# A change to a kernel

A Trainium2 kernel in raw Bass. Each change is traced through the code before it is run; then its result is given, and at the end why.

## The inputs

The reference program's inputs, by name, type and shape:

~~~text
x: float32 [2, 1024, 288]
cond_1152: float32 [2, 288]
L0_cond_P: float32 [288, 64]
L0_cond_W: float32 [2016, 288]
L0_cond_b: float32 [2016]
L1_cond_w_mod: float32 [288, 1728]
L1_cond_b_mod: float32 [1728]
L1_cond_w_qkv: float32 [288, 864]
L1_cond_b_qkv: float32 [864]
L1_cond_g_q: float32 [18]
L1_cond_g_k: float32 [18]
L1_cond_w_proj: float32 [288, 288]
L1_cond_b_proj: float32 [288]
L1_cond_w1: float32 [288, 1152]
L1_cond_b1: float32 [1152]
L1_cond_w2: float32 [1152, 288]
L1_cond_b2: float32 [288]
~~~

## The kernel

This version passes the check below. Parts that the changes do not touch are left out, as marked.

~~~python
from contextlib import ExitStack
import numpy as np
import concourse.bass as bass
from concourse import mybir
F32 = mybir.dt.float32
F16 = mybir.dt.float16
ALU = mybir.AluOpType
ACT = mybir.ActivationFunctionType
AX = mybir.AxisListType
B, T, H = 2, 1024, 288
D = 64
NH, HD = 16, 18
MLP = 4 * H
P128 = 128
TILES = T // P128
NT = B * TILES
KC = 96
NC = H // KC
HG = 4
GROUPS = B * NH // HG
GW = HG * HD
PARTS = 3
ROWS = 64
HP = HG // 2
PV_LAG = 2
EPS = 1e-6
SCORE_BOUND = 60.0
BLK = 8
LAG = 9
SQUARINGS = 8
TAYLOR = 6
ROUNDS = SQUARINGS + TAYLOR
FF = MLP // P128
CH = 256
REM = H - 2 * P128
BIAS = slice(PARTS * REM, PARTS * REM + 2)
REM_ROWS = BIAS.stop
W_SCALE = 64.0
# ... lines 39 to 62 stand in the diff
    at = [[] for _ in range(D + LAG)]
    first = 13
    for n in range(4 * NC):
        at[first + n].append(("angles", n))
    at[31].append(("lower", 0))
    at[33].append(("skew", 0))
    at[35].append(("term", 0))
    for n in range(TAYLOR):
        at[36 + 2 * n].append(("product", n))
        if n + 1 < TAYLOR - 1:
            at[37 + 2 * n].append(("term", n + 1))
    for n in range(TAYLOR, ROUNDS):
        at[48 + 3 * (n - TAYLOR)].append(("product", n))
    rest = [("z0", n) for n in range(NT // 2 * NC)] + [("mod", n) for n in range(4 * NC)]
    late = [("modT", n) for n in range(4)]
    cost = {"product": 2}
    for it in range(5, D + LAG - 1):
# ... lines 80 to 82 left out
        while rest and sum(cost.get(kind, 1) for kind, _ in at[it]) < room:
# ... lines 84 to 88 left out
def build(nc, x, x_t, cond_t, P, P_t, W_fold, b_fold, w_mod, b_mod_cols, b_mod, w_qkv, b_qkv, g_q, g_k,
          w_proj, b_proj, w1, b1_cols, w2, b2, out):
    with ExitStack() as ctx:
        def sb(name, shape, dt=F32):
            return ctx.enter_context(nc.sbuf_tensor(name, shape, dt))
        def sem(name):
            return ctx.enter_context(nc.semaphore(name))
        ps = ctx.enter_context(nc.psum_tensor("ps", [P128, 8, 512], F32))
        ident = sb("ident", [P128, P128])
        ident16 = sb("ident16", [P128, P128], F16)
        neg_half = sb("neg_half", [P128, 1])
        x_sb = sb("x_sb", [P128, NT, H])
        o_tok = sb("o_tok", [P128, GROUPS, TILES, GW])
# ... lines 102 to 129 left out
        prob = arena1[:, :].rearrange("p (s q) -> p s q", s=8)
# ... lines 131 to 135 left out
        qk_op = arena2[:, 0:4096].bitcast(F16).rearrange("p (s a h t) -> p s a h t", s=2, a=2, h=HP)
        qk_split = arena2[:, 4096:6144].bitcast(F16).rearrange("p (t a h r) -> p t a h r", t=TILES, a=2, h=HG)
# ... lines 138 to 159 left out
        w1_sb = qk_mem[:, 0:3 * MLP].rearrange("p (c n) -> p c n", c=3)
        w2_sb = qk_mem[:, half_qk:half_qk + FF * H].rearrange("p (m n) -> p m n", m=FF)
        w1_h = arena2[:, 6144:7872].bitcast(F16).rearrange("p (c n) -> p c n", c=3)
        w1_l = arena2[:, 7872:9024].bitcast(F16).rearrange("p (c n) -> p c n", c=2)
# ... lines 164 to 167 left out
        v_op = sb("v_op", [P128, 2, TILES, HG, 32])
        o_acc = sb("o_acc", [P128, T])
        den_inv = sb("den_inv", [P128, TILES, HG])
        q_factor = sb("q_factor", [P128, 1])
# ... lines 172 to 241 left out
        xT_head = [qk_mem[0:KC, 4352:4352 + NC * T].rearrange("p (c t) -> p c t", c=NC),
                   v_all[0:KC, :, :, :, :].rearrange("p g t h d -> p (g t h d)")[:, 0:NC * T].rearrange("p (c t) -> p c t", c=NC)]
# ... lines 244 to 246 left out
        w1_loaded, w2_loaded = sem("w1_loaded"), sem("w2_loaded")
# ... lines 248 to 258 left out
        v_ready, vsb_ready, foldb_ready, vparts_ready = sem("v_ready"), sem("vsb_ready"), sem("foldb_ready"), sem("vparts_ready")
        lowT_psum, lowT_ready, skew_psum, skew_ready = sem("lowT_psum"), sem("lowT_ready"), sem("skew_psum"), sem("skew_ready")
        xp_ready, x_ready, k_psum, k_ready = sem("xp_ready"), sem("x_ready"), sem("k_psum"), sem("k_ready")
# ... lines 262 to 267 stand in the diff
        gate_ready, wsum_ready, wscale, wcen_ready, rows_ready = (
            sem("gate_ready"), sem("wsum_ready"), sem("wscale"), sem("wcen_ready"), sem("rows_ready"))
        zslot_ready, xkept, qkv_psum, v_kept = sem("zslot_ready"), sem("xkept"), sem("qkv_psum"), sem("v_kept")
# ... lines 271 to 273 left out
        sq_ready, ssq_ready, kg_ready, hsd_ready, hrstd_ready, qkn_ready = (
            sem("sq_ready"), sem("ssq_ready"), sem("kg_ready"), sem("hsd_ready"), sem("hrstd_ready"), sem("qkn_ready"))
        split_h, split_ready = sem("split_h"), sem("split_ready")
        t_psum, op_ready, s_ready, exp_done, pv_done = sem("t_psum"), sem("op_ready"), sem("s_ready"), sem("exp_done"), sem("pv_done")
        vop_set, vop_ready, oacc_ready, oT_psum, den_ready, o_ready = (
            sem("vop_set"), sem("vop_ready"), sem("oacc_ready"), sem("oT_psum"), sem("den_ready"), sem("o_ready"))
        g_step, flag_ready, row_in, row_turned, row_ops_ready, row_q_ready = (
            sem("g_step"), sem("flag_ready"), sem("row_in"), sem("row_turned"), sem("row_ops_ready"), sem("row_q_ready"))
        row_s, row_max_ready, row_shift_ready, row_exp, row_pt_psum, row_pt_ready, row_o, row_rcp_ready, row_done = (
            sem("row_s"), sem("row_max_ready"), sem("row_shift_ready"), sem("row_exp"), sem("row_pt_psum"), sem("row_pt_ready"),
            sem("row_o"), sem("row_rcp_ready"), sem("row_done"))
# ... lines 285 to 298 left out
        def wait(eng, s, value):
            if not isinstance(value, int) or value > 0:
                eng.wait_ge(s, value)
        def pairs_of(body):
            half = CHUNKS // B
# ... lines 304 to 315 left out
        def where(eng, shifted, body):
            eng.wait_ge(flag_ready, 2)
            ok = eng.value_load(unshifted_ok[0:1, 0:1], min_val=0, max_val=1)
            with eng.If(ok < 1 if shifted else ok > 0):
                body()
        def where_shifted(eng, body):
            where(eng, True, body)
# ... lines 323 to 328 left out
        ROW_TILES = B * NH * TILES
        @block.sync
        def _(sp):
# ... lines 332 to 362 left out
            low = slice(REM, 2 * REM)
            sp.dma_start(wqkv_high[low, 2, :], wrem_low[low, :]).then_inc(rem_moved, 16)
            sp.dma_start(wqkv_high[BIAS.start + 1:BIAS.stop, 2, :], wrem_low[BIAS.start:BIAS.start + 1, :]).then_inc(rem_moved, 16)
            for r in range(2):
                sp.wait_ge(modrow_ready, r + 1)
                for b in range(B):
                    at = (64, 32)[r] + b
# ... lines 370 to 385 left out
        def _(pool):
# ... lines 387 to 503 left out
            def low_part(n, j):
                low = slice(2 * REM, 3 * REM)
# ... lines 506 to 542 left out
            def c_inputs(n, j, b):
                t = n - TILES * b
                wait(pool, oT2_psum, n - 1)
                pool.tensor_copy(o_row[:, j, :].rearrange("p (g f) -> p g f", g=4),
                                 o_tok[:, 4 * b:4 * b + 4, bass.ds(t, 1), :].rearrange("p g t f -> p g (t f)")).then_inc(orow_ready, 1)
                wait(pool, x2_ready, n - 1)
                pool.tensor_tensor(x_gb[:, j, :], x_sb[:, bass.ds(n, 1), :].rearrange("p t f -> p (t f)"),
                                   gate_bias[:, 0, b, :], ALU.add).then_inc(xgb_ready, 1)
            def c_low(n, j):
                low = slice(2 * REM, 3 * REM)
                pool.wait_ge(oT2_ready, n + 1)
                wait(pool, proj_ready, n - 1)
                for rows, cs in ((P128, slice(0, 2)), (PARTS * REM, slice(2, 3))):
                    pool.tensor_copy(oT2_h[0:rows, j, cs, :], oT2[0:rows, j, cs, :]).then_inc(ocast_ready, 1)
                pool.wait_ge(ocast_ready, 2 * n + 2)
                pool.tensor_tensor(oT2_l[:, j, :, :], oT2[:, j, 0:2, :], oT2_h[:, j, 0:2, :], ALU.subtract).then_inc(olow_step, 1)
                pool.wait_ge(olow_step, n + 1)
                pool.tensor_tensor(oT2_h[low, j, 2, :], oT2[low, j, 2, :], oT2_h[low, j, 2, :], ALU.subtract).then_inc(olow_ready, 1)
# ... lines 561 to 565 left out
                pool.tensor_tensor(rstd[:, j:j + 1], var_eps[:, j:j + 1], neg_half[:, 0:1], ALU.pow).then_inc(rstd2_ready, 1)
            def c_out_residual(c_no, n, j, b):
# ... lines 568 to 581 stand in the diff
                if b_next is not None:
                    for j in range(2):
# ... lines 584 to 593 left out
        def _(act):
# ... lines 595 to 657 left out
            def modulate(n, j, b):
                act.wait_ge(xT_psum, n + 1)
                wait(act, low_ready, n - 1)
                for c in range(3):
                    rows = P128 if c < 2 else PARTS * REM
                    ins = act.activation(xT[0:rows, j, c, :], ps[0:rows, 1, P128 * c:P128 * c + P128], ACT.Identity,
                                         scale=mod_cols[0:rows, 1, c, b:b + 1], bias=mod_cols[0:rows, 0, c, b:b + 1])
                ins.then_inc(xT_ready, 1)
            def cast(n, j):
# ... lines 667 to 669 left out
                act.activation(xT_h[0:PARTS * REM, j, 2, :], xT[0:PARTS * REM, j, 2, :], ACT.Copy).then_inc(cast_ready, 1)
            act.wait_ge(z0_ready, NT // 2)
# ... lines 672 to 679 left out
            def step_a(n, j, batch):
# ... lines 681 to 683 left out
                wait(act, ssq_ready, n)
# ... lines 685 to 688 left out
                wait(act, hrstd_ready, n)
                act.activation(head_sd, head_ssq, ACT.Sqrt, bias=eps_head[:, :]).then_inc(hsd_ready, 1)
                act.wait_ge(qkv_psum, 3 * n + 3)
                t = n - TILES * batch[0]
                act.activation(v_all[:, 4 * batch[0]:4 * batch[0] + 4, bass.ds(t, 1), :, :].rearrange("p g t h d -> p g (t h d)"),
                               ps[:, 4 + 3 * j, 0:H].rearrange("p (g f) -> p g f", g=4), ACT.Copy, scale=1.0 / W_SCALE).then_inc(v_kept, 1)
                if batch[2] is not None:
# ... lines 696 to 715 stand in the diff
                               bias=row_shift, accum_out=row_den).then_inc(row_exp, 1)
            where_shifted(act, lambda: head_rows(act, lambda g, h, m: None, row_tile_act))
            def c_turn_o(n, j, first=False):
                banks = (C_FIRST_BANKS if first else C_BANKS)[j]
                act.wait_ge(oT2_psum, n + 1)
                wait(act, olow_ready, n - 1)
                for rows, cs in ((P128, slice(0, 2)), (PARTS * REM, slice(2, 3))):
                    ins = act.activation(oT2[0:rows, j, cs, :], ps[0:rows, banks[0], P128 * cs.start:P128 * cs.stop]
                                         .rearrange("p (c k) -> p c k", k=P128), ACT.Copy)
                ins.then_inc(oT2_ready, 1)
            def c_turn_x(n, j, b, first=False):
                banks = (C_FIRST_BANKS if first else C_BANKS)[j]
                act.wait_ge(xT2_psum, n + 1)
                for c in range(3):
                    rows = P128 if c < 2 else PARTS * REM
                    ins = act.activation(xn2T[0:rows, c, P128 * j:P128 * j + P128], ps[0:rows, banks[2], P128 * c:P128 * c + P128],
                                         ACT.Identity, scale=mod_cols[0:rows, 3, c, b:b + 1], bias=mod_cols[0:rows, 2, c, b:b + 1])
                ins.then_inc(xT2_ready, 1)
# ... lines 734 to 737 left out
            def chunk_c(c_no, n0, b, b_next):
                for m in range(FF):
                    act.wait_ge(h_psum, FF * c_no + m + 1)
                    act.activation(hid[:, m, :], ps[:, 3 + m % 3, 0:CH], ACT.Gelu_apprx_tanh,
                                   scale=1.0 / W_SCALE, bias=b1_sb[:, m:m + 1]).then_inc(h_ready, 1)
# ... lines 743 to 751 left out
        def _(pe):
# ... lines 753 to 780 left out
            def angles(n):
# ... lines 782 to 785 left out
                for g in range(4):
                    at = 512 * g + P128 * part
# ... lines 788 to 791 left out
            def head_z0(n):
# ... lines 793 to 798 left out
                for j in range(2):
                    at = P128 * (2 * q % TILES + j)
# ... lines 801 to 821 left out
            def expm_term(n, squaring):
                to, j = 3 + (n + 1) % 2, TAYLOR - n
# ... lines 824 to 836 left out
            def expm_product(n):
                to, j = 3 + (n + 1) % 2, TAYLOR - n
# ... lines 839 to 860 left out
            def modulation(n):
                r, half, c = n // (2 * NC), n // NC % 2, n % NC
# ... lines 863 to 912 left out
            def rotate(n, j, b):
                pe.wait_ge(zslot_ready, n + 1)
                wait(pe, xrot_ready, n)
                pe.matmul(ps[:, 0, 0:H], z_slot[halves(j), :], Y[halves(j), b, :], start=True, stop=True,
                          tile_position=(D * j, 0)).then_inc(rot_ready, 1)
            def turn(n):
                pe.wait_ge(xn_ready, n + 1)
                wait(pe, xT_ready, n)
                for c in range(2):
                    pe.transpose(ps[:, 1, P128 * c:P128 * c + P128], xn[:, P128 * c:P128 * c + P128], ident[:, :])
                for g in range(PARTS):
                    mm = pe.matmul(ps[REM * g:REM * g + REM, 1, 2 * P128:3 * P128], xn[:, 2 * P128:H], ident[:, :],
                                   start=True, stop=True, tile_position=(0, REM * g))
                mm.then_inc(xT_psum, 1)
            def qkv(n, j, a):
                to, cols = ps[:, 2 + 3 * j + a, 0:H], slice(H * a, H * a + H)
                for c in range(2):
# ... lines 930 to 944 stand in the diff
            turn(0)
            rotate(2, 0, 0)
# ... lines 947 to 949 left out
            def step_a(n, j, batch):
                pe.wait_ge(low_ready, n + 1)
                wait(pe, qkn_ready, 2 * n - 2)
                wait(pe, v_kept, n - 1)
# ... lines 954 to 956 left out
                    rotate(n + 3, 1 - j, batch[3])
                if batch[2] is not None:
# ... lines 959 to 1038 stand in the diff
                    for t in range(TILES):
                        mm = pe.transpose(ps[0:HD, 2 * a + t // 4, P128 * (t % 4):P128 * (t % 4) + P128], row_qk[:, a, t, :], ident[:, :])
                mm.then_inc(row_turned, 1)
            def row_tile_pe(g, h, t, n):
# ... lines 1043 to 1047 left out
                for kt in range(TILES):
                    mm = pe.transpose(ps[:, 6 + kt // 4, P128 * (kt % 4):P128 * (kt % 4) + P128], row_p[:, P128 * kt:P128 * kt + P128], ident[:, :])
                mm.then_inc(row_pt_psum, 1)
                pe.wait_ge(row_pt_ready, n + 1)
                for kt in range(TILES):
# ... lines 1053 to 1059 stand in the diff
                banks = (C_FIRST_BANKS if first else C_BANKS)[j]
                pe.wait_ge(orow_ready, n + 1)
                if not first:
                    wait(pe, oT2_ready, n)
                for c in range(2):
                    pe.transpose(ps[:, banks[0], P128 * c:P128 * c + P128], o_row[:, j, P128 * c:P128 * c + P128], ident[:, :])
                for g in range(PARTS):
                    mm = pe.matmul(ps[REM * g:REM * g + REM, banks[0], 2 * P128:3 * P128], o_row[:, j, 2 * P128:H], ident[:, :],
                                   start=True, stop=True, tile_position=(0, REM * g))
                mm.then_inc(oT2_psum, 1)
            def c_project(n, j, first=False):
                banks = (C_FIRST_BANKS if first else C_BANKS)[j]
                pe.wait_ge(olow_ready, n + 1)
                if not first:
                    wait(pe, xT2_ready, n - j)
                to = ps[:, banks[1], 0:H]
# ... lines 1076 to 1078 left out
                pe.matmul(to, oT2_h[0:PARTS * REM, j, 2, :], wp_h[0:PARTS * REM, 2, :], start=False, stop=True).then_inc(proj_ready, 1)
# ... lines 1080 to 1090 left out
            def c_up(c_no, n0, m):
# ... lines 1092 to 1094 left out
                to, cols = ps[:, 3 + m % 3, 0:CH], slice(P128 * m, P128 * m + P128)
                for c in range(2):
                    for i, (w, xs) in enumerate(((w1_h, xn2_h), (w1_h, xn2_l), (w1_l, xn2_h))):
                        pe.matmul(to, w[:, c, cols], xs[:, c, :], start=(c == i == 0), stop=False)
                pe.matmul(to, w1_h[0:PARTS * REM, 2, cols], xn2_h[0:PARTS * REM, 2, :], start=False, stop=True).then_inc(h_psum, 1)
            def c_down(c_no, j, ms):
                if ms.start == 0:
                    wait(pe, gated2_ready[j], c_no)
                tokens = slice(P128 * j, P128 * j + P128)
# ... lines 1104 to 1111 left out
            pe.wait_ge(wproj_split, 2)
            for step in (c_turn_o, c_project):
                for j in range(2):
# ... lines 1115 to 1121 stand in the diff
                    if b_next is not None:
                        if m == 0:
                            c_turn_o(n0 + 2, 0)
# ... lines 1125 to 1139 left out
        def _(dve):
            Z, M, N = ps[:, 0, :], ps[:, 1, :], ps[:, 2, :]
            def silu_of_cond():
                dve.wait_ge(silu_step, 3)
                dve.reciprocal(ex[:, :, :], ex[:, :, :]).then_inc(silu_step, 1)
                dve.wait_ge(silu_step, 4)
                dve.tensor_tensor(silu[:, :, 0:B], ex[:, :, :], cond_sb[:, :, :], ALU.mult).then_inc(silu_ready, 1)
# ... lines 1147 to 1164 left out
            def m_step(k):
# ... lines 1166 to 1168 left out
                at, r_at = k // BLK % 2, D + k // BLK
# ... lines 1170 to 1191 left out
            def modulation_columns():
                dve.wait_ge(modT_psum, 2)
                chunks = ((P128, slice(0, 2)), (PARTS * REM, slice(2, 3)))
                for s, (bank, row) in enumerate(((5, 0), (5, 32), (5, 96), (6, 0))):
                    for rows, cs in chunks:
                        src = ps[0:rows, bank, 0:3 * P128].rearrange("p (c q) -> p c q", c=3)[:, cs, row:row + B]
# ... lines 1198 to 1203 left out
            for it in range(D + LAG):
# ... lines 1205 to 1210 left out
                for kind, n in EXTRAS[it - 1] if it > 0 else ():
                    if kind == "modT" and n == 3:
# ... lines 1213 to 1216 left out
            dve.tensor_tensor_reduce(out=junk[:, :], in0=signs[:, :], in1=eye2[0:D, :], scale=-2.0, scalar=0.0,
                                     op0=ALU.mult, op1=ALU.add, accum_out=sign_of[:, :]).then_inc(sign_ready, 1)
            dve.wait_ge(diagrs_ready, D // BLK)
            dve.wait_ge(sign_ready, 1)
            dve.tensor_scalar(Winv[:, :], Z[0:D, D:2 * D], diag_rs[:, 0:1], sign_of[:, 0:1], ALU.mult, ALU.mult).then_inc(winv_ready, 1)
            def tile_of(n):
                return x_sb[:, bass.ds(n, 1), :].rearrange("p t f -> p (t f)")
# ... lines 1224 to 1230 stand in the diff
                    dve.wait_ge(split_h, 2 * g + 1 + a)
                    dve.tensor_tensor(part[low][:, :, a], src[:, :, a], part[0][:, :, a], ALU.subtract).then_inc(split_ready, 1)
                    dve.tensor_copy(part[high][:, :, a], part[0][:, :, a]).then_inc(split_ready, 1)
            def rotated(n, j, stats_of=None):
# ... lines 1235 to 1237 left out
                wait(dve, xkept, n - 1)
# ... lines 1239 to 1245 left out
            def normalise(n, j, stats_of=None):
                dve.wait_ge(rstd_ready, n + 1)
                wait(dve, xT_psum, n)
                if stats_of is not None:
                    dve.wait_ge(stats_ready, stats_of + 1)
                dve.tensor_scalar(xn[:, :], x_cur[:, j, :], mean_var[:, j, 0:1], rstd[:, j:j + 1], ALU.subtract, ALU.mult).then_inc(xn_ready, 1)
            def square_sums(n):
                dve.wait_ge(sq_ready, n + 1)
                dve.tensor_reduce(head_ssq, qk_sq.rearrange("p a (h d) -> p (a h) d", d=HD), AX.X, ALU.add).then_inc(ssq_ready, 1)
            def head_norms(n, t, j, b):
                dve.wait_ge(hsd_ready, n + 1)
                wait(dve, qkn_ready, 2 * n)
                dve.reciprocal(head_rstd, head_sd).then_inc(hrstd_ready, 1)
                dve.wait_ge(hrstd_ready, n + 1)
                for a, src in enumerate((ps[:, 2 + 3 * j, 0:H], ps[:, 3 + 3 * j, 0:H])):
                    dve.tensor_tensor(qkn[:, 4 * b:4 * b + 4, bass.ds(t, 1), a, :, :].rearrange("p g t h d -> p g (t h) d"),
                                      src.rearrange("p (g h d) -> p g h d", g=4, h=HG),
                                      head_rstd[:, 16 * a:16 * a + 16].rearrange("p (g h) -> p g h", g=4).unsqueeze(3)
                                      .broadcast_to([P128, 4, HG, HD]), ALU.mult).then_inc(qkn_ready, 1)
            dve.wait_ge(rows_ready, 2)
            dve.tensor_tensor(xn[:, :], g_row[:, :], g_row[:, :], ALU.mult).then_inc(g_step, 1)
            dve.wait_ge(g_step, 1)
            dve.tensor_reduce(var_eps[:, 0:1], xn[:, :], AX.X, ALU.max).then_inc(g_step, 1)
            dve.wait_ge(g_step, 2)
            bound = HD * SCORE_BOUND ** 2
            dve.tensor_scalar(unshifted_ok[:, :], var_eps[0:1, 0:1], bound, None, ALU.is_le).then_inc(flag_ready, 1)
# ... lines 1272 to 1282 stand in the diff
            mean_and_variance(1)
            rotated(2, 0)
            normalise(1, 1, 2)
            mean_and_variance(0)
            normalise(2, 0)
            def step_a(n, j, batch):
                after = batch[3] is not None
                if after:
                    rotated(n + 3, 1 - j)
                    dve.wait_ge(stats_ready, n + 4)
# ... lines 1293 to 1299 stand in the diff
                if after:
                    normalise(n + 3, 1 - j)
                if isinstance(n, int) and n == TILES:
# ... lines 1303 to 1331 stand in the diff
                dve.tensor_scalar(wp_h[:, 0:2, :], w_proj_sb[:, 0:2, :], W_SCALE, None, ALU.mult).then_inc(wproj_half, 1)
                dve.wait_ge(wproj_half, 2)
                dve.scalar_tensor_tensor(out=wp_h[low, 2, :], in0=w_proj_sb[low, 2, :], scalar=W_SCALE, in1=wp_h[low, 2, :],
# ... lines 1335 to 1365 stand in the diff
                                    qkn[:, bass.ds(g, 1), :, a, bass.ds(h, 1), :].rearrange("p g t h d -> p (g t) h d")).then_inc(row_in, 1)
                dve.tensor_copy(row_v.unsqueeze(2), v_all[:, bass.ds(g, 1), :, bass.ds(h, 1), :].rearrange("p g t h d -> p (g t) h d")).then_inc(row_in, 1)
                dve.wait_ge(row_turned, m + 1)
                dve.tensor_copy(row_ops, ps[0:HD, 0:4, :].rearrange("p (a s) t -> p a (s t)", a=2)).then_inc(row_ops_ready, 1)
            def row_tile_dve(g, h, t, n):
                dve.wait_ge(row_ops_ready, HG * g + h + 1)
                dve.tensor_copy(row_q, row_ops[:, 0, :].rearrange("p (t q) -> p t q", q=P128)[:, bass.ds(t, 1), :].rearrange("p t q -> p (t q)")).then_inc(row_q_ready, 1)
# ... lines 1373 to 1375 left out
                dve.tensor_scalar(row_shift, row_max, -HD ** -0.5, None, ALU.mult).then_inc(row_shift_ready, 1)
# ... lines 1377 to 1379 left out
                dve.reciprocal(row_rcp, row_den).then_inc(row_rcp_ready, 1)
                dve.wait_ge(row_rcp_ready, n + 1)
                dve.wait_ge(row_o, n + 1)
                dve.tensor_scalar(o_tok[:, bass.ds(g, 1), bass.ds(t, 1), :].rearrange("p g t (h d) -> p (g t h) d", d=HD)[:, bass.ds(h, 1), :]
# ... lines 1384 to 1390 stand in the diff
                dve.wait_ge(proj_ready, n + 1)
                wait(dve, x2_ready, n)
                dve.scalar_tensor_tensor(out=gated, in0=ps[:, banks[1], 0:H], scalar=1.0 / W_SCALE, in1=gate[:, 0, b, :],
                                         op0=ALU.mult, op1=ALU.mult).then_inc(gated_ready, 1)
            def c_add(n, j, uses):
                dve.wait_ge(gated_ready, n + 1)
                dve.wait_ge(xgb_ready, n + 1)
                wait(dve, xgb2_ready[j], uses)
# ... lines 1399 to 1401 left out
            def c_mean_and_variance(n, j):
                dve.wait_ge(stats2_ready, n + 1)
                wait(dve, rstd2_ready, n - 1)
                dve.bn_aggr(mean_var[:, j, :], stats[:, j, :]).then_inc(mv2_ready, 1)
            def c_normalise(n, j):
                dve.wait_ge(rstd2_ready, n + 1)
                wait(dve, xT2_psum, n - 1)
                dve.tensor_scalar(xn_c[:, j, :], x_cur[:, j, :], mean_var[:, j, 0:1], rstd[:, j:j + 1], ALU.subtract, ALU.mult).then_inc(xn2_ready, 1)
            def split_x(n, j):
                dve.wait_ge(xT2_ready, n + 1)
                cols, low = slice(P128 * j, P128 * j + P128), slice(2 * REM, 3 * REM)
                dve.tensor_copy(xn2_h[0:PARTS * REM, 2, cols], xn2T[0:PARTS * REM, 2, cols]).then_inc(xh_ready, 1)
# ... lines 1414 to 1456 left out
    rows, cols = np.triu_indices(D, 1)
# ... lines 1458 to 1463 left out
def rows_of_128(vectors):
    full = vectors[:, :2 * P128].reshape(-1, 2, P128)
    rest = np.tile(vectors[:, 2 * P128:], (1, 4))[:, None, :]
# ... lines 1467 to 1503 left out
~~~

## The check

Each version is built for the chip and then run in the instruction-level simulator with its race detector on. The run must end, and the outputs must be finite and agree with the reference within bounds. A version can fail by a data race, a semaphore race, a deadlock, NaN or inf, wrong values, a read of memory that it has not written, or a refusal by the build. The simulator fills memory that was never written with NaN and refuses most reads of bytes that still belong to an earlier tile.

## Change 1, to the kernel above

~~~diff
--- before.py
+++ after.py
@@ -39,24 +39,11 @@
 CHUNKS = B * T // CH
 SH_MSA, SC_MSA, G_MSA, SH_MLP, SC_MLP, G_MLP = range(6)
 C_BANKS = ((0, 1, 2), (0, 2, 1))
-C_FIRST_BANKS = ((0, 1, 2), (6, 7, 3))
-T_AFTER = {7: 0, 9: 1}
-O_AFTER = 3
-def ring_units():
-    at, pairs = 0, []
-    for v in range(16):
-        units = [("S", 2 * v, at), ("S", 2 * v + 1, at + 1)]
-        at += 2
-        if v == O_AFTER:
-            units.append(("O", 0, at))
-            at += 1
-        if v in T_AFTER:
-            units.append(("T", T_AFTER[v], at))
-            at += 1
-        pairs.append(units)
-    return pairs, -(-at // 3) * 3
-RING_PAIRS, RING_LEN = ring_units()
-RING_AT = {p: (kind, n) for pair in RING_PAIRS for kind, n, p in pair}
+C_FIRST_BANKS = ((0, 1, 2), (4, 5, 3))
+SLOTS = 3
+PV, CHAIN = 6, 7
+O_PIECES = {1: 0, 3: 1}
+T_PIECES = {6: (0, 0), 7: (0, 1), 8: (1, 0), 9: (1, 1)}
 WEIGHT_SUMS = (24, 26, 28)
 WEIGHT_SCALES = (33, 34, 36, 38, 40, 42)
 def head_extras():
@@ -262,6 +249,7 @@
         z0_psum, z0_ready = sem("z0_psum"), sem("z0_ready")
         mod_psum, modrow_ready, modT_psum, modcol_ready = sem("mod_psum"), sem("modrow_ready"), sem("modT_psum"), sem("modcol_ready")
         wscaled, wqkv_split = sem("wscaled"), sem("wqkv_split")
+        w1_scaled, w1_half, w1_split = sem("w1_scaled"), sem("w1_half"), sem("w1_split")
         w_half, w_split, hh_ready, hl_ready, xh_ready, xsplit_ready = (
             sem("w_half"), sem("w_split"), sem("hh_ready"), sem("hl_ready"),
             sem("xh_ready"), sem("xsplit_ready"))
@@ -568,14 +556,34 @@
                 wait(pool, y_ready[j], c_no)
                 pool.tensor_tensor(x_gb2[:, j, :], x_cur[:, j, :],
                                    gate_bias[:, 1, b, :], ALU.add).then_inc(xgb2_ready[j], 1)
-            where(pool, False, lambda: pool.wait_ge(o_ready, GROUPS // 2))
-            where_shifted(pool, lambda: pool.wait_ge(row_done, ROW_TILES))
-            pool.wait_ge(t_psum, HP * GROUPS)
+            def split_up():
+                low, rest = slice(REM, 2 * REM), slice(0, PARTS * REM)
+                pool.wait_ge(w1_loaded, 16 * (1 + PARTS))
+                for c in range(2):
+                    pool.tensor_scalar(w1_sb[:, c, :], w1_sb[:, c, :], W_SCALE, None, ALU.mult).then_inc(w1_scaled, 1)
+                pool.tensor_scalar(w1_sb[rest, 2, :], w1_sb[rest, 2, :], W_SCALE, None, ALU.mult).then_inc(w1_scaled, 1)
+                pool.wait_ge(w1_scaled, 3)
+                for c in range(2):
+                    pool.tensor_copy(w1_h[:, c, :], w1_sb[:, c, :]).then_inc(w1_half, 1)
+                pool.tensor_copy(w1_h[rest, 2, :], w1_sb[rest, 2, :]).then_inc(w1_half, 1)
+                pool.wait_ge(w1_half, 3)
+                for c in range(2):
+                    pool.tensor_tensor(w1_l[:, c, :], w1_sb[:, c, :], w1_h[:, c, :], ALU.subtract).then_inc(w1_split, 1)
+                pool.wait_ge(w1_split, 2)
+                pool.tensor_tensor(w1_h[low, 2, :], w1_sb[low, 2, :], w1_h[low, 2, :], ALU.subtract).then_inc(w1_split, 1)
+                pool.wait_ge(w1_split, 3)
+            def split_up_after_rows():
+                pool.wait_ge(row_done, ROW_TILES)
+                split_up()
+            where(pool, False, split_up)
+            where_shifted(pool, split_up_after_rows)
+            pool.wait_ge(o_ready, GROUPS)
+            pool.wait_ge(t_psum, 2 * HP * GROUPS)
             for j in range(2):
                 c_inputs(j, j, 0)
             for j in range(2):
                 c_low(j, j)
-            pool.wait_ge(o_ready, GROUPS)
+            pool.wait_ge(o_ready, 2 * GROUPS)
             for j in range(2):
                 c_rstd(j, j)
             def chunk_c(c_no, n0, b, b_next):
@@ -696,20 +704,15 @@
                     cast(n + 2, j)
             tiles_of(act, step_a)
             def exp_unit(g, u):
-                act.wait_ge(s_ready, 32 * g + u + 1)
+                n = 32 * g + u
+                slot = 2 * (n % SLOTS)
+                act.wait_ge(s_ready, n + 1)
                 wait(act, pv_done, 16 * g + u // 2 - 3)
-                act.activation(prob[:, u % 8, :], ps[:, 2 * slot_of(u):2 * slot_of(u) + 2, :].rearrange("p a q -> p (a q)"),
+                act.activation(prob[:, u % 8, :], ps[:, slot:slot + 2, :].rearrange("p a q -> p (a q)"),
                                ACT.Exp, scale=HD ** -0.5).then_inc(exp_done, 1)
-            def slot_of(u):
-                return next(p for pair in RING_PAIRS for kind, n, p in pair if (kind, n) == ("S", u)) % 3
-            def group_b(g):
+            for g in range(GROUPS):
                 for u in range(32):
                     exp_unit(g, u)
-            group_b(0)
-            with act.Fori(0, GROUPS // 2 - 1) as i:
-                group_b(2 * i + 1)
-                group_b(2 * i + 2)
-            group_b(GROUPS - 1)
             def row_tile_act(g, h, t, n):
                 act.wait_ge(row_shift_ready, n + 1)
                 act.activation(row_p, ps[:, 4:6, :].rearrange("p a q -> p (a q)"), ACT.Exp, scale=HD ** -0.5,
@@ -930,15 +933,12 @@
                     for i, (xs, w) in enumerate(((xT_h, wqkv_high), (xT_h, wqkv_low), (xT_l, wqkv_high))):
                         pe.matmul(to, xs[:, j, c, :], w[:, c, cols], start=(c == i == 0), stop=False)
                 pe.matmul(to, xT_h[0:REM_ROWS, j, 2, :], wqkv_high[0:REM_ROWS, 2, cols], start=False, stop=True).then_inc(qkv_psum, 1)
-            def bank(slot, a):
-                return ps[:, 2 * slot + a, :]
-            def turn_qk(g_next, h, slot):
+            def turn_qk(g_next, h, a, bank):
                 pe.wait_ge(split_ready, 4 * g_next + 4)
-                for a in range(2):
-                    to = bank(slot, a).bitcast(F16)
-                    for t in range(TILES):
-                        mm = pe.transpose(to[:, P128 * t:P128 * t + P128],
-                                          qk_split[:, t, a, 2 * h:2 * h + 2, :].rearrange("p e r -> p (e r)"), ident16[:, :])
+                to = ps[:, bank, :].bitcast(F16)
+                for t in range(TILES):
+                    mm = pe.transpose(to[:, P128 * t:P128 * t + P128],
+                                      qk_split[:, t, a, 2 * h:2 * h + 2, :].rearrange("p e r -> p (e r)"), ident16[:, :])
                 mm.then_inc(t_psum, 1)
             rotate(0, 0, 0)
             rotate(1, 1, 0)
@@ -959,80 +959,74 @@
                     turn(n + 2)
                 if isinstance(n, int) and n == NT - 1:
                     pe.wait_ge(vop_set, 3)
-                    turn_qk(0, 0, 0)
+                    for a in range(2):
+                        turn_qk(0, 0, a, a)
                 qkv(n, j, 2)
             tiles_of(pe, step_a)
-            def slot_free(g, p, before, after):
-                back = (p - 3) % RING_LEN
-                while back not in RING_AT or back < p and (
-                        RING_AT[back][0] == "O" and not before or RING_AT[back][0] == "T" and not after):
-                    back = (back - 3) % RING_LEN
-                kind, n = RING_AT[back]
-                of = g if back < p else g - 1
-                if kind == "S":
-                    wait(pe, exp_done, 32 * of + n + 1)
-                elif kind == "T":
-                    wait(pe, op_ready, HP * of + HP + n + 1)
-                else:
-                    wait(pe, o_ready, of)
-            def scores(g, u, par, slot):
-                kt, a, h = u // 4, u // 2 % 2, u % 2
+            def scores(g, u):
+                a, kt, h = u // 16, u // 2 % TILES, u % 2
+                n = 32 * g + u
+                if n == 2:
+                    pe.wait_ge(qkn_ready, 2 * NT)
+                    pe.wait_ge(v_kept, NT)
+                wait(pe, exp_done, n - SLOTS + 1)
                 if u < 2:
-                    pe.wait_ge(op_ready, HP * g + h + 1)
+                    pe.wait_ge(op_ready, 2 * HP * g + 2 * h + 2)
                 for e in range(2):
                     rows = slice(ROWS * e, ROWS * e + ROWS)
-                    mm = pe.matmul(bank(slot, e), qk_op[rows, 1 - par, 1, h, P128 * kt:P128 * kt + P128],
-                                   qk_op[rows, 1 - par, 0, h, 512 * a:512 * a + 512], start=True, stop=True,
+                    mm = pe.matmul(ps[:, 2 * (n % SLOTS) + e, :], qk_op[rows, 1 - g % 2, 1, h, P128 * kt:P128 * kt + P128],
+                                   qk_op[rows, 1 - g % 2, 0, h, 512 * a:512 * a + 512], start=True, stop=True,
                                    tile_position=(ROWS * e, 0))
                 mm.then_inc(s_ready, 1)
-            def weigh_v(g, w, par):
-                kt, a = w // 2, w % 2
+            def weigh_v(g, w):
+                a, kt = w // TILES, w % TILES
                 pe.wait_ge(exp_done, 32 * g + 2 * w + 2)
-                if w < 2:
-                    pe.wait_ge(vop_ready, g + 1)
-                    wait(pe, oacc_ready, 2 * g + a - 1)
+                if kt == 0:
+                    if a == 0:
+                        pe.wait_ge(vop_ready, g + 1)
+                    wait(pe, oacc_ready, 2 * g + a)
                 for h in range(HG):
-                    mm = pe.matmul(ps[32 * h:32 * h + 32, 6 + a, :], v_op[:, par, kt, h, :],
+                    mm = pe.matmul(ps[32 * h:32 * h + 32, PV, :], v_op[:, g % 2, kt, h, :],
                                    prob[:, (2 * w + h // 2) % 8, 512 * (h % 2):512 * (h % 2) + 512], start=(kt == 0), stop=(kt == TILES - 1),
                                    tile_position=(0, 32 * h))
                 mm.then_inc(pv_done, 1)
-            def turn_o(g, slot):
-                pe.wait_ge(oacc_ready, 2 * g + 2)
-                for t in range(TILES):
-                    mm = pe.transpose(bank(slot, t // 4)[:, P128 * (t % 4):P128 * (t % 4) + P128], o_acc[:, P128 * t:P128 * t + P128],
+            def turn_o(g, i):
+                pe.wait_ge(oacc_ready, 2 * g + 1 + i)
+                for t in range(4 * i, 4 * i + 4):
+                    mm = pe.transpose(ps[:, CHAIN, P128 * (t % 4):P128 * (t % 4) + P128], o_acc[:, P128 * t:P128 * t + P128],
                                       ident[:, :])
                 mm.then_inc(oT_psum, 1)
-            def group_b(g, par, before, after):
+            pe.wait_ge(qkn_ready, 2 * NT - 2)
+            for a in range(2):
+                turn_qk(0, 1, a, 2 + a)
+            for g in range(GROUPS):
                 for v in range(16):
-                    for kind, n, p in RING_PAIRS[v]:
-                        if kind == "S":
-                            slot_free(g, p, before, after)
-                            if not before and n == 2:
-                                pe.wait_ge(qkn_ready, 2 * NT)
-                                pe.wait_ge(v_kept, NT)
-                            scores(g, n, par, p % 3)
-                        elif kind == "T" and after:
-                            slot_free(g, p, before, after)
-                            turn_qk(g + 1, n, p % 3)
-                        elif kind == "O" and before:
-                            slot_free(g, p, before, after)
-                            turn_o(g - 1, p % 3)
-                        if kind == "S" and n % 2 == 1:
-                            if v >= PV_LAG:
-                                weigh_v(g, v - PV_LAG, par)
-                            elif before:
-                                weigh_v(g - 1, 16 - PV_LAG + v, 1 - par)
-            pe.wait_ge(qkn_ready, 2 * NT - 2)
-            turn_qk(0, 1, 1)
-            group_b(0, 0, False, True)
-            with pe.Fori(0, GROUPS // 2 - 1) as i:
-                group_b(2 * i + 1, 1, True, True)
-                group_b(2 * i + 2, 0, True, True)
-            group_b(GROUPS - 1, 1, True, False)
+                    scores(g, 2 * v)
+                    scores(g, 2 * v + 1)
+                    if v >= PV_LAG:
+                        weigh_v(g, v - PV_LAG)
+                    elif g > 0:
+                        weigh_v(g - 1, 16 - PV_LAG + v)
+                    if g > 0 and v in O_PIECES:
+                        i = O_PIECES[v]
+                        if i == 0:
+                            wait(pe, op_ready, 2 * HP * (g + 1))
+                        else:
+                            pe.wait_ge(o_ready, 2 * g - 1)
+                        turn_o(g - 1, i)
+                    if g + 1 < GROUPS and v in T_PIECES:
+                        h, a = T_PIECES[v]
+                        if h == a == 0:
+                            wait(pe, o_ready, 2 * g)
+                        else:
+                            pe.wait_ge(op_ready, 2 * HP * (g + 1) + 2 * h + a)
+                        turn_qk(g + 1, h, a, CHAIN)
             for w in range(16 - PV_LAG, 16):
-                weigh_v(GROUPS - 1, w, 1)
+                weigh_v(GROUPS - 1, w)
+            for i in range(2):
+                wait(pe, o_ready, 2 * GROUPS - 2 + i)
+                turn_o(GROUPS - 1, i)
             pe.wait_ge(exp_done, 32 * GROUPS)
-            turn_o(GROUPS - 1, 2)
             def row_head_pe(g, h, m):
                 pe.wait_ge(row_in, 3 * m + 3)
                 for a in range(2):
@@ -1053,7 +1047,7 @@
                     mm = pe.matmul(ps[:, 0, 0:HD], row_pT[:, P128 * kt:P128 * kt + P128], row_v[:, kt, :], start=(kt == 0), stop=(kt == TILES - 1))
                 mm.then_inc(row_o, 1)
             def row_attention():
-                pe.wait_ge(o_ready, GROUPS)
+                pe.wait_ge(o_ready, 2 * GROUPS)
                 head_rows(pe, row_head_pe, row_tile_pe)
             where_shifted(pe, row_attention)
             def c_turn_o(n, j, first=False):
@@ -1115,7 +1109,8 @@
                     step(j, j, True)
             for j in range(2):
                 c_turn_x(j, j, True)
-            pe.wait_ge(w_split, 6)
+            pe.wait_ge(w1_split, 3)
+            pe.wait_ge(w_split, 3)
             def chunk_c(c_no, n0, b, b_next):
                 for m in range(FF):
                     c_up(c_no, n0, m)
@@ -1224,7 +1219,7 @@
             def split_qk(g):
                 src = qkn[:, bass.ds(g, 1), :, :, :, :].rearrange("p g t a h d -> p (g t) a h d")
                 part = [qk_split[:, :, :, :, HD * r:HD * r + HD] for r in range(PARTS)]
-                wait(dve, t_psum, HP * g)
+                wait(dve, t_psum, 2 * HP * g)
                 for a in range(2):
                     dve.tensor_copy(part[0][:, :, a], src[:, :, a]).then_inc(split_h, 1)
                 for a, low, high in ((0, 2, 1), (1, 1, 2)):
@@ -1272,11 +1267,13 @@
             dve.tensor_scalar(q_factor[:, :], var_eps[:, 0:1], bound, None, ALU.is_le).then_inc(flag_ready, 1)
             dve.wait_ge(flag_ready, 2)
             dve.wait_ge(x_loaded, 16 * B)
-            def read_operands(g, par, h, slot):
-                dve.wait_ge(t_psum, HP * g + h + 1)
-                dve.tensor_scalar(qk_op[:, 1 - par, 0, h, :], ps[:, 2 * slot, :].bitcast(F16), q_factor[:, :], None, ALU.mult)
-                ins = dve.tensor_copy(qk_op[:, 1 - par, 1, h, :], ps[:, 2 * slot + 1, :].bitcast(F16))
-                ins.then_inc(op_ready, 1)
+            def read_operands(g, h, a, bank):
+                dve.wait_ge(t_psum, 2 * HP * g + 2 * h + a + 1)
+                src = ps[:, bank, :].bitcast(F16)
+                if a == 0:
+                    dve.tensor_scalar(qk_op[:, 1 - g % 2, 0, h, :], src, q_factor[:, :], None, ALU.mult).then_inc(op_ready, 1)
+                else:
+                    dve.tensor_copy(qk_op[:, 1 - g % 2, 1, h, :], src).then_inc(op_ready, 1)
             rotated(0, 0)
             rotated(1, 1, 0)
             normalise(0, 0, 1)
@@ -1293,7 +1290,8 @@
                 square_sums(n)
                 if isinstance(n, int) and n == NT - 1:
                     for h in range(HP):
-                        read_operands(0, 0, h, h)
+                        for a in range(2):
+                            read_operands(0, h, a, 2 * h + a)
                 if after:
                     mean_and_variance(1 - j)
                 head_norms(n, n - TILES * batch[0], j, batch[0])
@@ -1303,29 +1301,38 @@
                     dve.wait_ge(kg_ready, TILES)
                     split_qk(0)
             tiles_of(dve, step_a)
-            def read_output(g):
-                for a in range(2):
-                    dve.wait_ge(pv_done, 16 * g + 15 + a)
-                    dve.tensor_copy(o_acc[:, 512 * a:512 * a + 512], ps[:, 6 + a, :]).then_inc(oacc_ready, 1)
-            def divide_output(g, slot):
-                dve.wait_ge(oT_psum, g + 1)
-                src = ps[:, 2 * slot:2 * slot + 2, :].rearrange("p a (t h d) -> p (a t) h d", h=HG, d=32)
-                dve.reciprocal(den_inv[:, :, :].unsqueeze(3), src[:, :, :, HD:HD + 1]).then_inc(den_ready, 1)
-                dve.wait_ge(den_ready, g + 1)
-                dve.tensor_tensor(o_tok[:, bass.ds(g, 1), :, :].rearrange("p g t (h d) -> p (g t) h d", d=HD), src[:, :, :, 0:HD],
-                                  den_inv[:, :, :].unsqueeze(3).broadcast_to([P128, TILES, HG, HD]), ALU.mult).then_inc(o_ready, 1)
-            units = [(kind, n, p % 3) for pair in RING_PAIRS for kind, n, p in pair if kind != "S"]
-            def group_b(g, par, before, after):
-                if before:
-                    read_output(g - 1)
-                for kind, n, slot in units:
-                    if kind == "T" and after:
-                        if n == 0:
-                            split_qk(g + 1)
-                        read_operands(g + 1, 1 - par, n, slot)
-                    if kind == "O" and before:
-                        divide_output(g - 1, slot)
-            def split_weights():
+            def read_output(g, a):
+                dve.wait_ge(pv_done, 16 * g + 8 * a + 8)
+                wait(dve, oT_psum, 2 * g + a - 1)
+                dve.tensor_copy(o_acc[:, 512 * a:512 * a + 512], ps[:, PV, :]).then_inc(oacc_ready, 1)
+            def divide_output(g, i):
+                dve.wait_ge(oT_psum, 2 * g + 1 + i)
+                src = ps[:, CHAIN, :].rearrange("p (t h d) -> p t h d", h=HG, d=32)
+                half = slice(4 * i, 4 * i + 4)
+                dve.reciprocal(den_inv[:, half, :].unsqueeze(3), src[:, :, :, HD:HD + 1]).then_inc(den_ready, 1)
+                dve.wait_ge(den_ready, 2 * g + 1 + i)
+                dve.tensor_tensor(o_tok[:, g:g + 1, half, :].rearrange("p g t (h d) -> p (g t) h d", d=HD), src[:, :, :, 0:HD],
+                                  den_inv[:, half, :].unsqueeze(3).broadcast_to([P128, 4, HG, HD]), ALU.mult).then_inc(o_ready, 1)
+            def group_b(g):
+                if g > 0:
+                    read_output(g - 1, 1)
+                    divide_output(g - 1, 0)
+                if g + 1 < GROUPS:
+                    split_qk(g + 1)
+                if g > 0:
+                    divide_output(g - 1, 1)
+                if g + 1 < GROUPS:
+                    for h, a in ((0, 0), (0, 1), (1, 0)):
+                        read_operands(g + 1, h, a, CHAIN)
+                if g == 0:
+                    split_proj()
+                if g + 1 == GROUPS:
+                    dve.wait_ge(vop_ready, GROUPS)
+                    where(dve, False, split_down)
+                read_output(g, 0)
+                if g + 1 < GROUPS:
+                    read_operands(g + 1, 1, 1, CHAIN)
+            def split_proj():
                 low = slice(REM, 2 * REM)
                 dve.wait_ge(proj_loaded, 16 * (2 + PARTS))
                 dve.tensor_scalar(wp_h[0:PARTS * REM, 2, :], w_proj_sb[0:PARTS * REM, 2, :], W_SCALE, None, ALU.mult).then_inc(wproj_half, 1)
@@ -1335,31 +1342,19 @@
                                          op0=ALU.mult, op1=ALU.subtract).then_inc(wproj_split, 1)
                 dve.scalar_tensor_tensor(out=wp_l, in0=w_proj_sb[:, 0:2, :], scalar=W_SCALE, in1=wp_h[:, 0:2, :],
                                          op0=ALU.mult, op1=ALU.subtract).then_inc(wproj_split, 1)
-                dve.wait_ge(w1_loaded, 16 * (1 + PARTS))
-                dve.tensor_scalar(w1_h[0:PARTS * REM, 2, :], w1_sb[0:PARTS * REM, 2, :], W_SCALE, None, ALU.mult).then_inc(w_half, 1)
-                dve.tensor_scalar(w1_h[:, 0:2, :], w1_sb[:, 0:2, :], W_SCALE, None, ALU.mult).then_inc(w_half, 1)
-                dve.wait_ge(w_half, 2)
-                dve.scalar_tensor_tensor(out=w1_h[low, 2, :], in0=w1_sb[low, 2, :], scalar=W_SCALE, in1=w1_h[low, 2, :],
-                                         op0=ALU.mult, op1=ALU.subtract).then_inc(w_split, 1)
-                for c in range(2):
-                    dve.scalar_tensor_tensor(out=w1_l[:, c, :], in0=w1_sb[:, c, :], scalar=W_SCALE, in1=w1_h[:, c, :],
-                                             op0=ALU.mult, op1=ALU.subtract).then_inc(w_split, 1)
+            def split_down():
                 dve.wait_ge(w2_loaded, 16)
                 dve.tensor_scalar(w2_h, w2_sb, W_SCALE, None, ALU.mult).then_inc(w_half, 1)
-                dve.wait_ge(w_half, 3)
+                dve.wait_ge(w_half, 1)
                 for ms in (slice(0, 3), slice(3, 6), slice(6, 9)):
                     dve.scalar_tensor_tensor(out=w2_l[:, ms, :], in0=w2_sb[:, ms, :], scalar=W_SCALE, in1=w2_h[:, ms, :],
                                              op0=ALU.mult, op1=ALU.subtract).then_inc(w_split, 1)
             dve.wait_ge(kg_ready, NT)
-            group_b(0, 0, False, True)
-            with dve.Fori(0, GROUPS // 2 - 1) as i:
-                group_b(2 * i + 1, 1, True, True)
-                group_b(2 * i + 2, 0, True, True)
-            group_b(GROUPS - 1, 1, True, False)
-            dve.wait_ge(vop_ready, GROUPS)
-            where(dve, False, split_weights)
-            read_output(GROUPS - 1)
-            divide_output(GROUPS - 1, 2)
+            for g in range(GROUPS):
+                group_b(g)
+            read_output(GROUPS - 1, 1)
+            for i in range(2):
+                divide_output(GROUPS - 1, i)
             def row_head_dve(g, h, m):
                 for a in range(2):
                     dve.tensor_copy(row_qk[:, a, :, :].unsqueeze(2),
@@ -1384,7 +1379,7 @@
                                   .rearrange("p h d -> p (h d)"), ps[:, 0, 0:HD], row_rcp, None, ALU.mult).then_inc(row_done, 1)
             def row_attention():
                 head_rows(dve, row_head_dve, row_tile_dve)
-                split_weights()
+                split_down()
             where_shifted(dve, row_attention)
             def c_gate(n, j, b, first=False):
                 banks = (C_FIRST_BANKS if first else C_BANKS)[j]
~~~

### Trace

1. Hunks in order.
- Constants: the score ring goes. `SLOTS = 3` puts scores in banks 0-5, `PV, CHAIN = 6, 7`, and first C banks for j=1 become 4, 5, 3.
- Semaphores: `w1_scaled`, `w1_half`, `w1_split` are new.
- Pool: `split_up` (w1) arrives, and the `o_ready` and `t_psum` thresholds double.
- ACT: `exp_unit` takes its slot from n % 3, and `Fori` becomes a Python loop.
- PE: `turn_qk` does one operand per bank. `scores`, `weigh_v` and `turn_o` are reordered by half a.
- PE tail: new `o_ready`, `w1_split` and `w_split` waits.
- DVE: `read_operands`, `read_output` and `divide_output` work in halves. Weight splitting divides into `split_proj` and `split_down`.

2. Do scores and probabilities match? GROUPS = 2·16/4 = 8. Unit u has a=u//16, kt=u//2%8, h=u%2. For w=0, units 0 and 1 have a=0, kt=0. For w=9, units 18 and 19 give a=1, kt=1, and `weigh_v` computes 9//8=1, 9%8=1. For w=15, units 30 and 31 give a=1, kt=7. The `prob` index (2w+h//2)%8 and half h%2 agree with bank e. ACT reuses `prob[u % 8]` after w'=u//2-4 completes, a count of 16g+u//2-3, exactly its wait.

3. Is a score bank overwritten early? n=3 waits `exp_done` 1, n=17 waits 15 and n=255 waits 253; each covers n-3. n=0 uses banks 0,1 after `op_ready` 2, and n=1 uses banks 2,3 after 4. n=2 uses banks 4,5: bank 4 held tile 14's v, bank 5 tile 15's q. `qkn_ready` 32 and `v_kept` 16 cover both, and also banks 6 and 7 from tile 15.

4. The initial transposes use banks 0,1, then 2,3 after `qkn_ready` 30, so tile 14's q and k have been read. DVE waits `t_psum` 1, 2, 3, 4 and reads those banks. Both engines order the operands h0a0, h0a1, h1a0, h1a1.

5. Is bank 6 safe with only one accumulator? Half a begins with `wait(pe, oacc_ready, 2 * g + a)`. For g=0 this is 0, then 1; for g=4 it is 8, then 9; for g=7 it is 14, then 15. DVE reads at `pv_done` 16g+8 and 16g+16. Within a half, kt=0 starts and kt=7 stops, while the four heads write separate quadrants. The Trainium skill's PSUM page makes the start flag clear bits per bank and quadrant, so the heads do not clear each other.

6. Bank 7 at g=4: `turn_o(3,0)` waits `op_ready` 20, the last operand of group 4. `turn_o(3,1)` waits `o_ready` 7, after `divide_output(3,0)`. T (0,0) waits `o_ready` 8; the next T pieces wait `op_ready` 21, 22, 23, each the previous piece's read. At g=0, step 3 frees the bank before v=6. At the tail, `turn_o(7,0)` waits 14 and `turn_o(7,1)` waits 15. A full T piece is 8·128 fp16 = 2048 bytes, one bank. A half of `o_acc` is 4·128 fp32, also one bank.

7. `o_acc` reuse: `read_output(g,a)` waits `oT_psum` 2g+a-1. For g=4, a=0 this is 7, `turn_o(3,0)`; for a=1 it is 8, `turn_o(3,1)`. At the tail, `read_output(7,1)` waits 14. Each guards exactly its half.

8. `split_qk(g+1)` waits `t_psum` 4(g+1), the end of the transposes from group g's split. `qk_op` for g+1 replaces the one `scores(g-1)` read. DVE writes it only after a T piece issued at v=6 of g, and the Trainium skill's TensorE page says matmuls complete in program order, so those score reads are past.

9. Does the single PV bank close a cycle? At middle g=4, PE v=0,1 supplies pv 14 and 15 of group 3, then `turn_o(3,0)`. Its `op_ready` 20 comes from the end of DVE `group_b(3)`. DVE then reads half 1, divides half 0 and splits group 5; PE v=3 supplies the second turn. T pieces at v=6,7,8 alternate with reads. At v=9, `weigh_v(4,7)` precedes T (1,1), which needs count 23, already supplied. DVE then does `read_output(4,0)`, satisfying `weigh_v(4,8)` at v=10. No circle. At g=0, the o pieces are skipped on both engines. At g=7, the T pieces are skipped on both.

10. At g=7 DVE runs `split_down` before `read_output(7,0)`, so PE v=10 now depends on `w2_loaded` and `vop_ready` 8. Could the w2 load wait for late attention work, or the projection load wait past group 0 for `split_proj`? The SP load conditions and the addresses of `w_proj_sb`, `wp_h`, `wp_l` and `w2_h` are in omitted lines. The printed lines show only that w2 uses `qk_mem`, whose last unshifted read is `split_qk(7)` in group 6, so no printed circular requirement appears. Group 0 reaches `split_proj` after T pieces that follow all of phase A on PE.

11. Pool's w1 work: `w1_loaded` 64 precedes the scaling; three `w1_scaled` increments precede the fp16 copies; three `w1_half` increments precede the subtractions. Rows 32:64 of chunk 2 become low remainders; rows 0:32 and 64:96 stay high. This equals the old DVE result, including the factor 64. Operands are SBUF only, legal for Pool. `w1_h` begins at 6144, beyond `qk_split`, so pending transposes are not overwritten. Other tenants of 6144:9024 are not printed; the verdict cannot rest on them. The shifted path waits all `row_done` first.

12. Consumers: PE waits `w1_split` 3 and `w_split` 3, totals produced on either flag branch. Projection still waits `wproj_split` 2. Pool's `o_ready` 8 means groups 0-3, batch 0, and 16 means all; `t_psum` totals 8·4=32.

13. First C banks: PE waits `exp_done` 256 before touching banks 0-5. `c_up` later uses 3, 4, 5. Bank 4 was read by ACT before `olow_ready` 2, awaited by projection. Bank 5 was read by `c_gate` before `xn2_ready`, awaited in `c_turn_x` if its omitted-diff-free form follows the visible `xn2_ready` increment; that wait line is unseen. Bank 3 is read before `xT2_ready`, then `split_x` feeds PE.

14. The shapes of `divide_output` agree: source [128,4,4,32], reciprocal [128,4,4,1], product [128,4,4,18]. `den_ready` counts 2g+1+i match one increment per half.

15. The forecast is a pass. The riskiest new access is CHAIN bank 7, shared by output turns and operand turns, closed by `wait(pe, o_ready, 2 * g)` and the `op_ready` waits. The residual risk is the earlier weight splitting against load conditions and aliases not printed, which could give a deadlock or a data race.

Verdict before the run: it passes the check (chance of passing: 77 in 100).

### Result

The version passed the check. It also gave the right result on a Trainium2 chip.

## Why change 1 passed

A near version failed with a data race:

~~~text
RaceCondition: Serialization hazard (Pool instruction with Q7 core 2 reading SBUF partitions 32-47 then Pool instruction with Q7 core 0 reading SBUF partitions 32-47): the earlier instruction is Pool instruction #218 and engine Pool is only synchronized with Pool instructions through #216 when the current instruction issues; two Q7 cores both reading, or both writing, the same 16 SBUF partitions at the same time can corrupt data and hang the Pool engine (seen on trn2 hardware). Make the Pool engine wait for the earlier instruction's completion before it issues the current one.
Earlier instruction:
[cut]
~~~

From that version to this one:

~~~diff
--- before.py
+++ after.py
@@ -250,5 +250,5 @@
         mod_psum, modrow_ready, modT_psum, modcol_ready = sem("mod_psum"), sem("modrow_ready"), sem("modT_psum"), sem("modcol_ready")
         wscaled, wqkv_split = sem("wscaled"), sem("wqkv_split")
-        w1_scaled, w1_half = sem("w1_scaled"), sem("w1_half")
+        w1_scaled, w1_half, w1_split = sem("w1_scaled"), sem("w1_half"), sem("w1_split")
         w_half, w_split, hh_ready, hl_ready, xh_ready, xsplit_ready = (
             sem("w_half"), sem("w_split"), sem("hh_ready"), sem("hl_ready"),
@@ -569,6 +569,8 @@
                 pool.wait_ge(w1_half, 3)
                 for c in range(2):
-                    pool.tensor_tensor(w1_l[:, c, :], w1_sb[:, c, :], w1_h[:, c, :], ALU.subtract).then_inc(w_split, 1)
-                pool.tensor_tensor(w1_h[low, 2, :], w1_sb[low, 2, :], w1_h[low, 2, :], ALU.subtract).then_inc(w_split, 1)
+                    pool.tensor_tensor(w1_l[:, c, :], w1_sb[:, c, :], w1_h[:, c, :], ALU.subtract).then_inc(w1_split, 1)
+                pool.wait_ge(w1_split, 2)
+                pool.tensor_tensor(w1_h[low, 2, :], w1_sb[low, 2, :], w1_h[low, 2, :], ALU.subtract).then_inc(w1_split, 1)
+                pool.wait_ge(w1_split, 3)
             def split_up_after_rows():
                 pool.wait_ge(row_done, ROW_TILES)
@@ -1108,5 +1110,6 @@
             for j in range(2):
                 c_turn_x(j, j, True)
-            pe.wait_ge(w_split, 6)
+            pe.wait_ge(w1_split, 3)
+            pe.wait_ge(w_split, 3)
             def chunk_c(c_no, n0, b, b_next):
                 for m in range(FF):
~~~

The easiest place to break is the end of `split_up` on Pool. `w1_l[:, c, :]` is computed by instructions that start at partition 0, so core 2 reads partitions 32-47. The next subtraction takes `w1_sb[low, 2, :]` and `w1_h[low, 2, :]` with `low = slice(REM, 2 * REM)`, rows 32 to 63. Counted from that start, core 0 reads partitions 32-47.

The message states the rule: two cores reading, or both writing, the same 16 partitions at once can corrupt data and hang Pool. The Trainium skill's GPSIMD page supplies the mechanism: consecutive Pool instructions are no barrier between cores.

The near version had nothing between these subtractions, and its message reports core 2 then core 0 on 32-47. Instruction #218 is likely the `c = 1` subtraction. Now `pool.wait_ge(w1_split, 2)` makes both full-width subtractions complete first. The separate semaphore matters because DVE also increments `w_split`, so that count would not identify Pool's work.

`pool.wait_ge(w1_split, 3)` likewise completes the start-32 subtraction before later Pool work in `c_inputs`; its removal alone is not run. PE keeps a full count through `w1_split` 3 and `w_split` 3. The earlier kernel did this split on DVE.

The trace in hindsight. The outcome was right, but the decisive Pool check was missing. Step 11 counted the `w1_split` increments' predecessors and stated "Operands are SBUF only, legal for Pool", yet did not compare the cores of start-0 and start-32 instructions or cite the waits at 2 and 3. Steps 3 to 9 close the bank, `o_acc` and ordering risks; the recount agrees, for example 20, 7, 8, 21, 22, 23 for bank 7 at g=4. Steps 10, 11 and 13 left load conditions, aliases and the body of `c_turn_x` open because those lines are left out. The pass shows no fault from them in the checked run, and the chip run gave the right result.

To carry over. When work moves to Pool and consecutive instructions start at different partitions, map each one's cores from its own start, and check for a completion wait wherever different cores touch the same 16 partitions, even if both only read.
